# A change to a kernel

A Trainium2 kernel in raw Bass. Each change is traced through the code before it is run; then its result is given, and at the end why.

## The inputs

The reference program's inputs, by name, type and shape:

~~~text
x: float32 [4, 1024, 256]
ctx_768: float32 [4, 64, 192]
L0_xattn_Wq1: float32 [256, 1024]
L0_xattn_Wk1: float32 [256, 1024]
L0_xattn_Wv1: float32 [256, 1024]
L0_xattn_Wo1: float32 [1024, 256]
L0_xattn_bo1: float32 [256]
L0_xattn_Wq2: float32 [256, 1024]
L0_xattn_Wk2: float32 [192, 1024]
L0_xattn_Wv2: float32 [192, 1024]
L0_xattn_Wo2: float32 [1024, 256]
L0_xattn_bo2: float32 [256]
L0_xattn_Wp: float32 [256, 2048]
L0_xattn_bp: float32 [2048]
L0_xattn_W2: float32 [1024, 256]
L0_xattn_b2: float32 [256]
L0_xattn_g1: float32 [256]
L0_xattn_be1: float32 [256]
L0_xattn_g2: float32 [256]
L0_xattn_be2: float32 [256]
L0_xattn_g3: float32 [256]
L0_xattn_be3: float32 [256]
~~~

## The kernel

This version passes the check below. Parts that the changes do not touch are left out, as marked.

~~~python
from collections import namedtuple
from contextlib import ExitStack
import concourse.bass as bass
from concourse import mybir
from concourse.alu_op_type import AluOpType as ALU
F32 = mybir.dt.float32
F32R = mybir.dt.float32r
ACT = mybir.ActivationFunctionType
AX = mybir.AxisListType
PART = 128
BANK = 512
EPS = 1e-5
SEMAPHORES = """
# ... lines 14 to 20 stand in the diff
    sum_inverse oT_scaled x1_added x2_added soft_max soft_sub soft_sum soft_inverse p2T_v gated u_lo y_added
    ln_root ln_centred ln_rows_a hT_hi hT_full kv2_a wq2T_in keys2_a values2_a split_hi v_copied shift_in exponential oT_written sum_copied
    keys2_hi keys2_lo_v exp2_first exp2 p2T_a gelu u_hi
"""
Semaphores = namedtuple("Semaphores", SEMAPHORES.split())
class Waits:
    def __init__(self, engine):
        self.engine, self.seen = engine, {}
    def wait_ge(self, semaphore, value):
        if self.seen.get(semaphore.name, 0) < value:
            self.engine.wait_ge(semaphore, value)
            self.seen[semaphore.name] = value
def numbered(keys):
    return {key: i + 1 for i, key in enumerate(keys)}
def block_kernel(nc, x, ctx, Wq1, Wk1, Wv1, Wo1, bo1, Wq2, Wk2, Wv2, Wo2, bo2, Wp, bp, W2, b2,
                 g1, be1, g2, be2, g3, be3, out):
    B, N, DIM = x.shape
    M, CD = ctx.shape[1:]
    INNER = Wq1.shape[1]
    DH = 64
    HEADS = INNER // DH
    HB = HEADS // 2
    SCALE = DH ** -0.5
    FF = W2.shape[0]
    KT = DIM // PART
    PAIRS = HEADS // 2
    TILES = N // PART
    CHUNKS = N // BANK
    TPC = BANK // PART
# ... lines 50 to 62 left out
    ROUNDS = NC * TILES
    TERMS = ((0, 0), (0, 1), (1, 0))
    FIRST = ((0, 0),)
    stack = ExitStack()
    with stack:
        def sb(name, shape, dt=F32):
            return stack.enter_context(nc.sbuf_tensor(name, shape, dt))
        def ps(name, shape):
            return stack.enter_context(nc.psum_tensor(name, shape, F32))
        def overlay(*specs):
            with ExitStack() as scope:
                return [scope.enter_context(nc.sbuf_tensor(n, [PART, *shape], dt)) for n, shape, dt in specs]
        ident = sb("ident", [PART, PART])
        eps = sb("eps", [PART, 1])
        cols = sb("cols", [PART, 6, KT])
        bp_col = sb("bp_col", [PART, 2 * FT])
        rows = sb("rows", [PART, 3, DIM])
        xres = sb("xres", [PART, 2, TILES, DIM])
        hT = sb("hT", [PART, 2, KT, N], F32R)
        xn = sb("xn", [PART, TPC, DIM])
        stats = sb("stats", [PART, TILES, 6])
        mv1 = sb("mv1", [PART, TILES, 2])
        mv2 = sb("mv2", [PART, NT, 2])
        mv3 = sb("mv3", [PART, NT, 2])
        sd = sb("sd", [PART, NT])
        rs1 = sb("rs1", [PART, TILES])
        rs2 = sb("rs2", [PART, NT])
        rs3 = sb("rs3", [PART, NT])
# ... lines 91 to 98 stand in the diff
            ("acc", [2, 2, BANK], F32),
            ("qk1", [4, N], F32R),
            ("sums", [BANK], F32),
# ... lines 102 to 108 stand in the diff
            ("wv", [2, KT, BANK], F32R),
            ("wo1", [PAIRS, DIM], F32),
            ("pT_more", [PROBS - 4, 2, BANK], F32))
        qk = (qk0, qk1)
        (wkv2, wq2, wq2T, kv2, _, wo2, keys2) = overlay(
            ("wkv2", [2, 2, INNER], F32),
            ("wq2", [KT, INNER], F32),
            ("wq2T", [PAIRS, DIM], F32),
            ("kv2", [2, PAIRS, B * M], F32),
            ("kv2_rest", [8 * BANK], F32),
            ("wo2", [PAIRS, DIM], F32),
            ("keys2", [B, KT, INNER], F32))
        (_, ctx_sb, ctxT) = overlay(
            ("before_ctx", [18 * N], F32),
            ("ctx_sb", [2, CD], F32),
            ("ctxT", [2, B, M], F32))
        (values2,) = overlay(("values2", [B // 2, PAIRS, 2, DIM], F32))
        QF = 2 * FF // 4
        (wp0, wp1, wp2, wp3, _, crossB, w2, _, probs2, crossA, probs0, probs1, turned0, turned1, nmax2, lsum2, rsum2,
         _, turned2, valuesA, valuesB, _) = overlay(
            *((f"wp{q}", [2, KT, 2, QF // 2], F32R) for q in range(4)),
            ("oT_rest", [N], F32),
            ("crossB", [2, KT, INNER], F32R),
            ("w2", [2, FT, DIM], F32R),
            ("uT0_kept", [8 * N], F32),
            ("probs2", [N], F32),
            ("crossA", [2, KT, INNER], F32R),
            ("probs0", [N], F32),
# ... lines 137 to 146 left out
        (wp0_in, wp1_in, wp2_in, wp3_in, _, w2_in) = overlay(
# ... lines 148 to 152 left out
        (_, uT0, _, uT1, _, gate, _, u_full) = overlay(
# ... lines 154 to 166 left out
        PJ = ps("project", [PART, BANK])
        banks = {"S0a": SC[0][:, 0:BANK], "S0b": SC[0][:, BANK:], "S1a": SC[1][:, 0:BANK],
                 "S1b": SC[1][:, BANK:], "T0": FS[:, 0:BANK], "T1": FS[:, BANK:], "PV": PV[:, :], "PJ": PJ[:, :]}
# ... lines 170 to 208 left out
        CTX_BANKS = ("S0a", "S0b", "S1a", "S1b", "PV", "PJ")
# ... lines 210 to 214 left out
        def p_tile(R):
            n = R % PROBS
            return pT_first[:, n] if n < 4 else pT_more[:, n - 4]
# ... lines 218 to 222 left out
        def slot(q):
# ... lines 224 to 244 left out
            elif w < 3 and P + 1 < B * PAIRS:
                last = [("qk", P + 1, (2, 1, 3)[w])]
            elif w == 3 and P + 2 < B * PAIRS and p != PAIRS - 2:
# ... lines 248 to 252 left out
            return [(*job, f"T{n % 2}") for n, job in enumerate(jobs)] + [(*job, "PJ") for job in last]
# ... lines 254 to 261 left out
        def _(e):
            need = Waits(e)
            free = dict.fromkeys(banks, ((s.const, 0),))
# ... lines 265 to 269 left out
            def turn_half(key, k, bank):
                need.wait_ge(*rows_there(key))
                need.wait_ge(s.const, 2)
                bank_free(bank)
                for j in range(TPC):
                    last = e.transpose(banks[bank][:, j * PART:(j + 1) * PART],
                                       xn[:, j, k * PART:(k + 1) * PART], ident[:, :])
# ... lines 277 to 284 left out
            def context_turn():
                for a in range(2):
                    for k, rows_k in ((0, PART), (1, CREST)):
                        bank = f"T{k}"
                        need.wait_ge(s.ctx_loaded, 16)
                        need.wait_ge(s.const, 2)
                        bank_free(bank)
                        e.transpose(banks[bank][0:rows_k, 0:PART], ctx_sb[:, a, k * PART:k * PART + rows_k],
                                    ident[:, :]).then_inc(s.ctx_turned, 1)
                        free[bank] = ((s.ctx_copied, 2 * a + k + 1),)
            def context_product(n):
# ... lines 296 to 298 left out
                need.wait_ge(s.padded, 2)
# ... lines 300 to 306 left out
            def turn_wq2():
                for k in range(KT):
                    for h in range(PAIRS // 4):
# ... lines 310 to 312 left out
                        for j in range(4):
                            p = 4 * h + j
                            last = e.transpose(banks[bank][:, j * PART:(j + 1) * PART],
                                               wq2[:, k, p * PART:(p + 1) * PART], ident[:, :])
                        last.then_inc(s.wq2_turned, 1)
                        free[bank] = ((s.wq2T_in, 2 * k + h + 1),)
            def fold_keys(p):
# ... lines 320 to 322 left out
                for k in range(KT):
                    for head, bank in enumerate(fold_banks(p)):
                        r = slice(head * DH, (head + 1) * DH)
# ... lines 326 to 330 left out
            def fold_values(n):
# ... lines 332 to 334 left out
                for o in range(2):
                    p = 2 * half + o
                    need.wait_ge(*ctx_there(PAIRS + p))
                    for head, bank in enumerate(fold_banks(n + PAIRS)):
                        r = slice(head * DH, (head + 1) * DH)
# ... lines 340 to 344 left out
            def project_qk(P, u, bank="PJ"):
                kind, c = (1 if u < 2 else 0), u % 2
                need.wait_ge(s.wqk_split, 2 * (P + 1))
                normed((1, P // PAIRS * CHUNKS + c))
                bank_free(bank)
                for i, (w, h) in enumerate(TERMS):
                    for k in range(KT):
                        last = e.matmul(banks[bank], wqk[:, P % 2, w, kind, k, :],
# ... lines 353 to 355 left out
                free[bank] = ((s.split_lo, qk_of[P, u]),)
            def project_v(D, jt, bank="PJ"):
                need.wait_ge(s.wv_split, 2 * (D + 1))
                normed((1, D // GROUPS_B * CHUNKS + jt // TPC))
                bank_free(bank)
                for i, (h, w) in enumerate(TERMS):
                    for k in range(KT):
                        last = e.matmul(banks[bank], hT[:, h, k, jt * PART:(jt + 1) * PART], wv[:, w, k, :],
                                        start=(i == k == 0), stop=(i == 2 and k == KT - 1))
                last.then_inc(s.v_projected, 1)
                free[bank] = ((s.v_copied, TILES * D + jt + 1),)
            def first_score(C, i):
                P, c, t, half, head = C // CHUNKS, C % CHUNKS, i // 4, i // 2 % 2, i % 2
                n = 4 * TPC * C + i
                need.wait_ge(s.split_hi, qk_of[P, 2 + c])
                need.wait_ge(s.split_hi, qk_of[P, half])
                bank_free(f"T{head}")
                need.wait_ge(s.row_max, max(n - 1, 0))
                q0, r = c * BANK + t * PART, slice(head * DH, (head + 1) * DH)
                for m, (w, h) in enumerate(FIRST):
                    last = e.matmul(FS[:, head * BANK:(head + 1) * BANK], qk[P % 2][r, w, q0:q0 + PART],
                                    qk[P % 2][r, 2 + h, half * BANK:(half + 1) * BANK],
                                    start=(m == 0), stop=(m == len(FIRST) - 1))
                last.then_inc(s.first_scored, 1)
                first_used[0] = n + 1
            def pass_free():
                need.wait_ge(s.row_max, first_used[0])
            def turn_max(C, bank="PJ"):
# ... lines 384 to 392 stand in the diff
                P, c = C // CHUNKS, C % CHUNKS
                bank, r = SC[R % 2][:, head * BANK:(head + 1) * BANK], slice(head * DH, (head + 1) * DH)
                if part < len(TERMS):
                    for u in (2 + c, jt // TPC):
                        need.wait_ge(s.split_hi, qk_of[P, u])
                        need.wait_ge(s.split_lo, qk_of[P, u])
                    if part == 0:
                        bank_free(f"S{R % 2}" + "ab"[head])
                    h, w = TERMS[part]
                    queries, keys = slice(c * BANK, (c + 1) * BANK), slice(jt * PART, (jt + 1) * PART)
                    e.matmul(bank, qk[P % 2][r, 2 + h, keys], qk[P % 2][r, w, queries], start=(part == 0), stop=False)
                else:
                    need.wait_ge(s.shift_in, C + 1)
                    need.wait_ge(s.const, 8)
                    e.matmul(bank, pick[r, :], shift[r, C % 2, :], start=False, stop=True).then_inc(s.scored, 1)
                    free[f"S{R % 2}" + "ab"[head]] = ((s.exponential, R + 1),)
            def attend(R):
                C, jt = R // TILES, R % TILES
                D, p = C // (4 * CHUNKS), C // CHUNKS % 4
                need.wait_ge(s.v_copied, TILES * D + jt + 1)
                need.wait_ge(s.exponential, R + 1)
                if jt == 0:
                    bank_free("PV")
                for head in range(2):
                    c0 = p * PART + head * DH
                    last = e.matmul(PV[head * DH:(head + 1) * DH, :], vT[:, v_slot(D, jt), c0:c0 + DH],
                                    p_tile(R)[:, head, :], start=(jt == 0), stop=(jt == TILES - 1))
                last.then_inc(s.attended, 1)
                if jt == TILES - 1:
                    free["PV"] = ((s.oT_written, C + 1),)
            def sum_keys(C, bank="PJ"):
                need.wait_ge(s.probs_added, (TILES - 1) * (C + 1))
                need.wait_ge(s.const, 5)
                bank_free(bank)
                for head in range(2):
                    last = e.matmul(banks[bank][head * DH:(head + 1) * DH, :], ones[:, :], acc[:, C % 2, head, :],
# ... lines 429 to 431 left out
            def out1(b, t, bank="PJ"):
# ... lines 433 to 435 left out
                for p in range(PAIRS):
                    last = e.matmul(banks[bank][:, 0:DIM], oT[:, (PAIRS * b + p) % PRING, t * PART:(t + 1) * PART],
                                    wo1[:, p, :], start=(p == 0), stop=(p == PAIRS - 1))
                last.then_inc(s.out1_product, 1)
                free[bank] = ((s.x1_added, TILES * b + t + 1),)
            def whole_array(jobs):
                if jobs:
                    pass_free()
                for job in jobs:
                    if job[0] == "qk":
                        project_qk(*job[1:])
                    elif job[0] == "v":
                        project_v(*job[1:])
                    elif job[0] == "max":
                        turn_max(*job[1:])
                    elif job[0] == "out1":
                        out1(*job[1:])
                    else:
                        turn_half(*job[1:])
            def score2(i):
                j, half_n = i // TILES, i // TPC % 2
                for half in range(2):
# ... lines 458 to 460 left out
                    if j:
                        need.wait_ge(s.keys2_lo, KT * j)
# ... lines 463 to 473 left out
            def turn2(i):
                for half in range(2):
                    bank = f"T{half}"
                    need.wait_ge(s.scaled2, i + 1)
                    bank_free(bank)
                    for j in range(4):
                        p = half * 4 + j
                        last = e.transpose(banks[bank][:, j * PART:(j + 1) * PART],
                                           probs[i % 3][:, p * PART:(p + 1) * PART], ident[:, :])
                    last.then_inc(s.turned2, 1)
                    free[bank] = ((s.p2T_v if half else s.p2T_a, i + 1),)
            def out2(i):
                bank, j = ("PJ", "PV")[i % 2], i // TILES
# ... lines 487 to 495 left out
            def ffn_up(c, f):
                i = c * FT + f
                q, o = f * 4 // FT, f % (FT // 4) * PART
                for which, bank in ((1, ("S0a", "S1a")[f % 2]), (0, ("S0b", "S1b")[f % 2])):
                    normed((3, c))
                    need.wait_ge(s.ffn_split, 4 * (q + 1))
# ... lines 502 to 509 left out
            def ffn_down(c, j):
                bank = ("PV", "PJ")[j % 2]
                need.wait_ge(s.u_hi, FT * (c + 1))
                need.wait_ge(s.u_lo, FT * (c + 1))
                need.wait_ge(s.ffn_split, 16)
# ... lines 515 to 538 left out
            for q in range(SPELLS):
                passes, parts = first_pass(q), [0, 0]
                for n in range(20):
                    for head in range(2):
# ... lines 543 to 545 left out
                        elif passes:
# ... lines 547 to 559 left out
            for i in range(NT + 3):
# ... lines 561 to 566 left out
                if i % TPC in (2, 3) and CHUNKS <= i // TPC + 1 < NCH:
                    turn_half((2, i // TPC + 1), i % TPC - 2, ("PJ", "PV")[i % 2])
                if 3 <= i < NT:
                    out2(i - 3)
                if i < TILES:
                    out1(B - 1, i, ("PJ", "PV")[i % 2])
# ... lines 573 to 585 left out
        def _(e):
# ... lines 587 to 599 left out
            def negate_means(mv, b):
                need.wait_ge(s.ln_turned, KT * CHUNKS * b)
                e.tensor_scalar(negmean[:, :], mv, -1.0, None, ALU.mult).then_inc(s.ln_negated, 1)
            def ln_rows(key, root, src, mv, rs, slots=range(TPC)):
                need.wait_ge(s.ln_rstd, root)
                need.wait_ge(s.ln_turned, KT * turn_of[key])
                for j in slots:
                    e.tensor_scalar(xn[:, j, :], src(j), mv[:, j, 0:1], rs[:, j:j + 1],
                                    ALU.subtract, ALU.mult).then_inc(s.ln_rows, 1)
# ... lines 609 to 620 left out
            def turn_half(key, k, bank):
                hi, lo = (hT[:, w, k, key[1] % 2 * BANK:(key[1] % 2 + 1) * BANK] for w in range(2))
                need.wait_ge(s.hT_hi, turned_by(key, k))
                if (key, k) in full_v:
                    need.wait_ge(s.cols_loaded, 96)
                    which = key[0] - 1
                    e.tensor_scalar(banks[bank], banks[bank], cols[:, 2 * which, k:k + 1],
                                    cols[:, 2 * which + 1, k:k + 1], ALU.mult, ALU.add).then_inc(s.hT_full_v, 1)
# ... lines 629 to 646 left out
                    e.tensor_copy(kv2[:, n // PAIRS, n % PAIRS, :], banks[CTX_BANKS[n % 6]][:, 0:B * M]
                                  ).then_inc(s.kv2_v, 1)
            def fold_keys(p):
                need.wait_ge(s.keys2_product, p + 1)
                need.wait_ge(s.ctx_product, 2 * PAIRS)
                e.tensor_scalar(keys2[:, :, :, p * PART:p * PART + DH],
                                banks[fold_banks(p)[0]].rearrange("p (k b m) -> p b k m", k=KT, b=B), SCALE, None, ALU.mult
                                ).then_inc(s.keys2_v, 1)
            def fold_values(n):
                half, b2 = divmod(n, B // 2)
                need.wait_ge(s.values2_product, n + 1)
                need.wait_ge(s.keys2_product, PAIRS)
                e.tensor_copy(values2[:, b2, 2 * half:2 * half + 2, 0, :],
                              banks[fold_banks(n + PAIRS)[0]].rearrange("p (o n) -> p o n", o=2)).then_inc(s.values2_v, 1)
            def split_qk(P, u, bank="PJ"):
                kind, c = (1 if u < 2 else 0), u % 2
                span = slice(c * BANK, (c + 1) * BANK)
                need.wait_ge(s.split_hi, qk_of[P, u])
                hi, lo = (qk[P % 2][:, 2 * kind + w, span] for w in range(2))
                e.scalar_tensor_tensor(lo, banks[bank], SCALE if kind == 0 else 1.0, hi.bitcast(F32),
                                       ALU.mult, ALU.subtract).then_inc(s.split_lo, 1)
            def row_max(C, i):
                t, half, head = i // 4, i // 2 % 2, i % 2
                need.wait_ge(s.first_scored, 4 * TPC * C + i + 1)
                need.wait_ge(s.max_in, max(TPC * C + t - 1, 0))
                e.tensor_reduce(nmax[:, t % 2, half, head:head + 1], FS[:, head * BANK:(head + 1) * BANK], AX.X, ALU.max,
                                negate=True).then_inc(s.row_max, 1)
            def gather_max(C, t):
# ... lines 675 to 682 stand in the diff
                need.wait_ge(s.oT_scaled, C)
                e.reciprocal(inv[:, part], sums[:, part]).then_inc(s.sum_inverse, 1)
            def out1(b, t, bank="PJ"):
                need.wait_ge(s.out1_product, TILES * b + t + 1)
                need.wait_ge(s.bias_added, bias_of[1, TILES * b + t])
                e.tensor_tensor(xres[:, b % 2, t, :], banks[bank][:, 0:DIM], xres[:, b % 2, t, :], ALU.add
                                ).then_inc(s.x1_added, 1)
                need.wait_ge(s.x1_added, TILES * b + t + 1)
                ln_stats(xres[:, b % 2, t, :], mv2[:, TILES * b + t, :], (2, TILES * b + t))
            def whole_array(jobs):
                for job in jobs:
                    if job[0] == "qk":
# ... lines 695 to 700 stand in the diff
                hi, lo = (keys_hl[0][:, w, k, half * BANK:(half + 1) * BANK] for w in range(2))
                need.wait_ge(s.keys2_hi, k + 1)
                last = e.tensor_tensor(lo, lo.bitcast(F32), hi.bitcast(F32), ALU.subtract)
                if half:
                    last.then_inc(s.keys2_lo_v, 1)
            def soften2(i):
                P3 = probs[i % 3][:, :].rearrange("p (h m) -> p h m", h=HEADS)
                need.wait_ge(s.exp2, i + 1)
                e.tensor_reduce(lsum2[:, i % 2, HB:], P3[:, HB:], AX.X, ALU.add).then_inc(s.soft_sum, 1)
                need.wait_ge(s.soft_sum, i + 1)
                need.wait_ge(s.scaled2, max(i - 1, 0))
                e.reciprocal(rsum2[:, i % 2, :], lsum2[:, i % 2, :]).then_inc(s.soft_inverse, 1)
            def exponential2(i):
                s3 = SC[i % 2][:, :].rearrange("p (h m) -> p h m", h=HEADS)
                P3 = probs[i % 3][:, :].rearrange("p (h m) -> p h m", h=HEADS)
                nm = nmax2[:, i % 2, :]
                need.wait_ge(s.scored2, 2 * i + 2)
                if i >= 2:
                    need.wait_ge(s.exp2, i - 1)
                    need.wait_ge(s.soft_sub, i - 1)
                e.tensor_reduce(nm, s3, AX.X, ALU.max, negate=True).then_inc(s.soft_max, 1)
                if i % TPC in (2, 3) and CHUNKS <= i // TPC + 1 < NCH:
                    turn_half((2, i // TPC + 1), i % TPC - 2, ("PJ", "PV")[i % 2])
                need.wait_ge(s.soft_max, i + 1)
                need.wait_ge(s.turned2, 2 * (i - 2) if i >= 3 else 0)
                need.wait_ge(s.max_turned, NC)
                if i == 2:
                    need.wait_ge(s.oT_scaled, NC)
                e.tensor_tensor(P3[:, HB:], s3[:, HB:], nm[:, HB:].unsqueeze(2).to_broadcast([PART, HB, M]), ALU.add
# ... lines 730 to 735 left out
            def out2(i):
                need.wait_ge(s.out2_product, i + 1)
                need.wait_ge(s.bias_added, bias_of[2, i])
                rows_of = xf[:, i // TPC % 4, i % TPC, :]
                e.tensor_tensor(rows_of, banks[("PJ", "PV")[i % 2]][:, 0:DIM], rows_of, ALU.add
# ... lines 741 to 743 left out
            def ffn_up(c, f):
# ... lines 745 to 749 left out
                e.scalar_tensor_tensor(u_full[:, i % 3, :], banks[("S0b", "S1b")[f % 2]], bp_col[:, f:f + 1],
                                       gate[:, i % 4, :], ALU.add, ALU.mult).then_inc(s.gated, 1)
                need.wait_ge(s.u_hi, i + 1)
                need.wait_ge(s.gated, i + 1)
                need.wait_ge(s.down_product, TPC * (c - 1) if c >= 2 else 0)
                e.tensor_tensor(uT[c % 2][:, 1, f, :], u_full[:, i % 3, :], uT[c % 2][:, 0, f, :].bitcast(F32),
                                ALU.subtract).then_inc(s.u_lo, 1)
            def ffn_down(c, j):
                need.wait_ge(s.down_product, TPC * c + j + 1)
                need.wait_ge(s.bias3_added, c + 1)
                e.tensor_tensor(xf[:, c % 4, j, :], banks[("PV", "PJ")[j % 2]][:, 0:DIM], xf[:, c % 4, j, :],
                                ALU.add).then_inc(s.y_added, 1)
            e.memset(wkv2[CREST:PART, :, 1, :], 0.0).then_inc(s.padded, 1)
            e.memset(ctxT[CREST:PART, 1, :, :], 0.0).then_inc(s.padded, 1)
            context_turn()
            for n in range(2 * PAIRS):
                context_product(n)
                if n >= PAIRS:
                    stats1(0, n - PAIRS)
            ln_inverse(rs1[:, :], (1, 0))
            for c in range(CHUNKS):
                norm1(c)
                turn_norm((1, c))
                for p in range(PAIRS // 2):
                    fold_keys(PAIRS // 2 * c + p)
            for u, bank in zip((0, 2, 1, 3), CTX_BANKS):
                split_qk(0, u, bank)
            for n in range(PAIRS // 2 * (B // 2)):
                fold_values(n)
            for i in range(4 * TPC):
# ... lines 780 to 785 stand in the diff
                    row_max(C, i)
                for C, i in first_pass(q)[3::4]:
                    gather_max(C, i // 4)
                if q:
                    whole_array(job for job in slot(q - 1) if job[-1] == "PJ")
                C, parts = quarters(q)
                for quarter in parts:
                    invert_sums(C, quarter)
                if b + 1 < B and 10 <= qb < 10 + TILES:
                    stats1(b + 1, qb - 10)
                if qb == QB - 8:
                    if b + 1 < B:
                        ln_inverse(rs1[:, :], (1, b + 1))
                        negate_means(mv1[:, :, 0], b + 1)
                    else:
                        ln_inverse(rs2[:, 0:NT - TILES], (2, 0))
                        negate_means(mv2[:, TILES * ORDER[0]:TILES * (ORDER[0] + 1), 0], b + 1)
                if q in (SPELLS - 2, SPELLS - 1):
                    split_keys(q - SPELLS + 2, 0)
                    split_keys(q - SPELLS + 2, 1)
                whole_array(job for job in slot(q) if job[-1] != "PJ")
            for i in range(NT + 3):
                if 0 <= i - 1 < NT:
                    soften2(i - 1)
                if i >= NT:
                    out2(i - 3)
                if 0 <= i - 2 < NT:
                    turn2(i - 2)
# ... lines 814 to 817 left out
                if i < TILES:
                    out1(B - 1, i, ("PJ", "PV")[i % 2])
# ... lines 820 to 844 left out
        def _(e):
            need = Waits(e)
            def ln_root(var, root, stat):
                need.wait_ge(s.ln_agg, stat_of[stat])
                need.wait_ge(s.const, 3)
# ... lines 850 to 870 left out
            def hT_free(key):
# ... lines 872 to 876 left out
                elif norm == 2 and i < CHUNKS:
                    need.wait_ge(s.qk_projected, qk_of[PAIRS * B - 1, 2 + i])
                    need.wait_ge(s.v_projected, GROUPS * TILES)
                elif norm == 2:
                    need.wait_ge(s.scored2, 2 * TPC * (i - 1))
                elif norm == 3 and i < CHUNKS:
                    need.wait_ge(s.scored2, 2 * TPC * (NCH - 1 + i))
                elif norm == 3:
# ... lines 885 to 899 left out
            def context_product(n):
                if n % 2:
                    need.wait_ge(s.ctx_product, n + 1)
                    e.copy(kv2[:, n // PAIRS, n % PAIRS, :], banks[CTX_BANKS[n % 6]][:, 0:B * M]).then_inc(s.kv2_a, 1)
            def turn_wq2():
                for k in range(KT):
                    for h in range(PAIRS // 4):
                        need.wait_ge(s.wq2_turned, 2 * k + h + 1)
                        e.copy(wq2T[:, 4 * h:4 * h + 4, k * PART:(k + 1) * PART],
                               banks[f"T{(2 * k + h) % 2}"].rearrange("p (j n) -> p j n", j=4)).then_inc(s.wq2T_in, 1)
            def fold_keys(p):
                need.wait_ge(s.keys2_product, p + 1)
                need.wait_ge(s.ctx_product, 2 * PAIRS)
                e.activation(keys2[:, :, :, p * PART + DH:(p + 1) * PART],
                             banks[fold_banks(p)[1]].rearrange("p (k b m) -> p b k m", k=KT, b=B), ACT.Copy, scale=SCALE
                             ).then_inc(s.keys2_a, 1)
            def fold_values(n):
                half, b2 = divmod(n, B // 2)
                need.wait_ge(s.values2_product, n + 1)
                need.wait_ge(s.keys2_product, PAIRS)
                e.copy(values2[:, b2, 2 * half:2 * half + 2, 1, :],
                       banks[fold_banks(n + PAIRS)[1]].rearrange("p (o n) -> p o n", o=2)).then_inc(s.values2_a, 1)
            def split_qk(P, u, bank="PJ"):
                kind, c = (1 if u < 2 else 0), u % 2
                need.wait_ge(s.qk_projected, qk_of[P, u])
                if P >= 2:
                    need.wait_ge(s.scored, 4 * TILES * (P - 1))
                if P:
                    need.wait_ge(s.keys2_stored, 16)
                e.activation(qk[P % 2][:, 2 * kind, c * BANK:(c + 1) * BANK], banks[bank], ACT.Copy,
                             scale=SCALE if kind == 0 else 1.0).then_inc(s.split_hi, 1)
            def copy_v(D, jt, bank="PJ"):
                n = TILES * D + jt
                need.wait_ge(s.v_projected, n + 1)
                need.wait_ge(s.values2_product, PAIRS // 2 * (B // 2))
                if D:
                    need.wait_ge(s.keys2_stored, 16)
                if n >= VRING:
# ... lines 938 to 947 stand in the diff
                if R >= PROBS:
                    before = R - PROBS
                    need.wait_ge(s.attended, before + 1)
                    need.wait_ge(s.probs_added, (TILES - 1) * (before // TILES) + max(before % TILES, 1))
                e.activation(p_tile(R).rearrange("p h n -> p (h n)"), SC[R % 2][:, :], ACT.Exp
                             ).then_inc(s.exponential, 1)
            def write_oT(C):
                P, c = C // CHUNKS, C % CHUNKS
                need.wait_ge(s.attended, TILES * (C + 1))
                need.wait_ge(s.values2_stored, 16)
                if P >= PRING:
                    b = (P - PRING) // PAIRS
                    need.wait_ge(s.out1_product, TILES * b + TPC * (c + 1))
                e.copy(oT[:, P % PRING, c * BANK:(c + 1) * BANK], PV[:, :]).then_inc(s.oT_written, 1)
            def copy_sums(C, bank="PJ"):
                need.wait_ge(s.summed, C + 1)
                need.wait_ge(s.sum_inverse, 4 * C)
                e.copy(sums[:, :], banks[bank]).then_inc(s.sum_copied, 1)
            def whole_array(jobs):
                for job in jobs:
                    if job[0] == "qk":
# ... lines 969 to 976 stand in the diff
                hi, lo = (keys_hl[j % 2][:, w, k, :] for w in range(2))
                need.wait_ge(s.keys2_loaded, 16 * (j + 1))
                e.copy(hi, lo.bitcast(F32)).then_inc(s.keys2_hi, 1)
            def exponential2(i):
                s3 = SC[i % 2][:, :].rearrange("p (h m) -> p h m", h=HEADS)
                P3 = probs[i % 3][:, :].rearrange("p (h m) -> p h m", h=HEADS)
                nm, ls = nmax2[:, i % 2, :], lsum2[:, i % 2, :]
                need.wait_ge(s.soft_max, i + 1)
                need.wait_ge(s.turned2, 2 * (i - 2) if i >= 3 else 0)
                need.wait_ge(s.scored, 2 * ROUNDS)
                need.wait_ge(s.max_turned, NC)
                if i == 2:
                    need.wait_ge(s.oT_scaled, NC)
                need.wait_ge(s.soft_inverse, max(i - 1, 0))
                for h in range(HB):
                    last = e.activation(P3[:, h], s3[:, h], ACT.Exp, bias=nm[:, h:h + 1], accum_out=ls[:, h:h + 1])
                last.then_inc(s.exp2_first, 1)
                need.wait_ge(s.soft_sub, i + 1)
                e.activation(probs[i % 3][:, BANK:], probs[i % 3][:, BANK:], ACT.Exp).then_inc(s.exp2, 1)
            def turn2(i):
                need.wait_ge(s.turned2, 2 * i + 1)
                need.wait_ge(s.out2_product, max(i - 2, 0))
                e.copy(turned[i % 3][:, 0:4, :].rearrange("p j n -> p (j n)"), banks["T0"]).then_inc(s.p2T_a, 1)
            def ffn_up(c, f):
                i = c * FT + f
                need.wait_ge(s.up_product, 2 * i + 1)
                need.wait_ge(s.bp_loaded, 16)
                need.wait_ge(s.out2_product, NT - TILES)
                need.wait_ge(s.gated, i - 3 if i >= 4 else 0)
                e.activation(gate[:, i % 4, :], banks[("S0a", "S1a")[f % 2]], ACT.Gelu,
                             bias=bp_col[:, FT + f:FT + f + 1]).then_inc(s.gelu, 1)
                need.wait_ge(s.gated, i + 1)
                need.wait_ge(s.down_product, TPC * (c - 1) if c >= 2 else 0)
                if c == 1:
                    need.wait_ge(s.out2_product, NT)
                e.copy(uT[c % 2][:, 0, f, :], u_full[:, i % 3, :]).then_inc(s.u_hi, 1)
            for n in range(2 * PAIRS):
                context_product(n)
            ln_root(mv1[:, :, 1], (1, 0), (1, TILES - 1))
            turn_wq2()
            for c in range(CHUNKS):
                turn_norm((1, c))
                for p in range(PAIRS // 2):
                    fold_keys(PAIRS // 2 * c + p)
            for u, bank in zip((0, 2, 1, 3), CTX_BANKS):
                split_qk(0, u, bank)
            for n in range(PAIRS // 2 * (B // 2)):
# ... lines 1024 to 1030 stand in the diff
                exponential(4 * q)
                exponential(4 * q + 1)
                if qb == QB - 9 and b + 1 < B:
                    ln_root(mv1[:, :, 1], (1, b + 1), (1, TILES * (b + 2) - 1))
                if qb == QB - 9 and b + 1 == B:
                    ln_root(mv2[:, 0:NT - TILES, 1], (2, 0), (2, NT - TILES - 1))
                if qb in (QB - 7, QB - 5):
                    norm_chunk(next_norm(b, int(qb == QB - 5))[1])
                if q in (SPELLS - 3, SPELLS - 2):
                    split_keys(0, q - SPELLS + 3)
                exponential(4 * q + 2)
                exponential(4 * q + 3)
                if q and q % 2 == 0:
                    write_oT(q // 2 - 1)
                    copy_sums(q // 2 - 1, "T1")
                whole_array(slot(q))
            write_oT(NC - 1)
            for i in range(NT + 3):
                if 0 <= i - 2 < NT:
                    turn2(i - 2)
                if i % TPC in (2, 3) and CHUNKS <= i // TPC + 1 < NCH:
                    turn_half((2, i // TPC + 1), i % TPC - 2, ("PJ", "PV")[i % 2])
                if i < NT:
                    exponential2(i)
                if i == 0:
                    copy_sums(NC - 1, "T0")
                if i in (TPC, 2 * TPC):
                    ln_root(mv2[:, NT - TILES + i - TPC:NT - TILES + i, 1], (2, B - 2 + i // TPC),
# ... lines 1059 to 1073 left out
        def _(e):
            need = Waits(e)
            def split_weights(raw, hi, lo, semaphore, n):
                e.tensor_scalar(hi, raw, 1.0, 1.0, ALU.mult, ALU.mult).then_inc(semaphore, 1)
                need.wait_ge(semaphore, 2 * n + 1)
                e.tensor_tensor(lo, raw, hi.bitcast(F32), ALU.subtract).then_inc(semaphore, 1)
            def split_wqk(P):
# ... lines 1081 to 1083 left out
                split_weights(raw_qk[:, :, :, :].rearrange(flat), wqk[:, P % 2, 0].rearrange(flat),
                              wqk[:, P % 2, 1].rearrange(flat), s.wqk_split, P)
            def split_wv(D):
# ... lines 1087 to 1089 left out
                split_weights(raw_v[:, :, :].rearrange(flat), wv[:, 0].rearrange(flat), wv[:, 1].rearrange(flat),
                              s.wv_split, D)
            def add_bias1(i):
                b, t0 = i // CHUNKS, i % CHUNKS * TPC
                for t in range(t0, t0 + TPC):
                    need.wait_ge(*rows_there((1, i)))
                    need.wait_ge(s.rows_loaded, 48)
                    e.tensor_tensor(xres[:, b % 2, t, :], xres[:, b % 2, t, :], rows[:, 0, :], ALU.add
                                    ).then_inc(s.bias_added, 1)
            def add_bias2(i, slots):
                for j in slots:
                    need.wait_ge(*rows_there((2, i)))
                    e.tensor_tensor(xf[:, i % 4, j, :], xf[:, i % 4, j, :], rows[:, 1, :], ALU.add
                                    ).then_inc(s.bias_added, 1)
            def add_bias3(i):
                need.wait_ge(*rows_there((3, i)))
                need.wait_ge(s.rows_loaded, 48)
                e.tensor_tensor(xf[:, i % 4], xf[:, i % 4], rows[:, 2:3, :].to_broadcast([PART, TPC, DIM]), ALU.add
                                ).then_inc(s.bias3_added, 1)
            def add_probs(R):
                C, jt = R // TILES, R % TILES
                total = acc[:, C % 2]
                need.wait_ge(s.exponential, R + 1)
                if jt == 1:
                    need.wait_ge(s.keys2_stored, 16)
                    need.wait_ge(s.summed, max(C - 1, 0))
                    e.tensor_tensor(total, p_tile(R - 1), p_tile(R), ALU.add).then_inc(s.probs_added, 1)
                else:
                    need.wait_ge(s.probs_added, (TILES - 1) * C + jt - 1)
                    e.tensor_tensor(total, total, p_tile(R), ALU.add).then_inc(s.probs_added, 1)
            def scale_oT(C):
                there = oT[:, C // CHUNKS % PRING, C % CHUNKS * BANK:(C % CHUNKS + 1) * BANK]
                need.wait_ge(s.sum_inverse, 4 * (C + 1))
                need.wait_ge(s.oT_written, C + 1)
                e.tensor_tensor(there, there, inv[:, :], ALU.mult).then_inc(s.oT_scaled, 1)
            def scale2(i):
                P3 = probs[i % 3][:, :].rearrange("p (h m) -> p h m", h=HEADS)
                need.wait_ge(s.soft_inverse, i + 1)
                e.tensor_tensor(P3, P3, rsum2[:, i % 2, :].unsqueeze(2).to_broadcast([PART, HEADS, M]), ALU.mult
                                ).then_inc(s.scaled2, 1)
            def split_keys(j, k, half):
                hi, lo = (keys_hl[j % 2][:, w, k, half * BANK:(half + 1) * BANK] for w in range(2))
                need.wait_ge(s.keys2_hi, KT * j + k + 1)
                last = e.tensor_tensor(lo, lo.bitcast(F32), hi.bitcast(F32), ALU.subtract)
                if half:
                    last.then_inc(s.keys2_lo, 1)
            def split_ffn(n):
                q, f4 = n // 2, FT // 4
                need.wait_ge(s.wp_loaded, 16 * 8)
                need.wait_ge(s.w2_loaded, 16)
                if n % 2:
                    part = slice(q * f4, (q + 1) * f4)
                    split_weights(w2_in[:, 1, part], w2[:, 0, part], w2[:, 1, part], s.ffn_split, n)
                else:
                    split_weights(wp_in[q][:, 1], wp[q][:, 0], wp[q][:, 1], s.ffn_split, n)
            e.memset(ident[:, :], 0.0).then_inc(s.const, 1)
            need.wait_ge(s.const, 1)
# ... lines 1147 to 1158 stand in the diff
            split_wqk(1)
            for c in range(CHUNKS):
                add_bias1(c)
            for q in range(SPELLS):
                P, b, qb = q // 4, q // QB, q % QB
                if q >= 4 and q % 2 == 0:
                    scale_oT(q // 2 - 2)
                if q == SPELLS - 1:
                    scale_oT(NC - 2)
                for R in range(4 * q, 4 * q + 4):
                    if R % TILES:
                        add_probs(R)
                if q % 16 == 2 and q // 16 + 1 < GROUPS:
                    split_wv(q // 16 + 1)
                if q % 4 == 1 and P + 2 < B * PAIRS:
                    split_wqk(P + 2)
                if b + 1 < B and qb in (QB - 6, QB - 3):
                    add_bias1(CHUNKS * (b + 1) + (qb == QB - 3))
            add_bias2(0, range(TPC))
            for i in range(NT + 3):
                if i == 2:
                    scale_oT(NC - 1)
                if 0 <= i - 1 < NT:
                    scale2(i - 1)
                if i == 2:
                    add_bias2(1, range(TPC))
                if i % TPC in (2, 3) and CHUNKS <= i // TPC + 1 < NCH:
                    add_bias2(i // TPC + 1, (2 * (i % TPC) - 4, 2 * (i % TPC) - 3))
# ... lines 1187 to 1194 left out
        def _(e):
# ... lines 1196 to 1198 left out
            def load_wqk(P):
                need.wait_ge(s.wqk_split, 2 * P)
                for i, w in enumerate((Wq1, Wk1)):
                    e.dma_start(raw_qk[:, i], w.rearrange("(k p) n -> p k n", p=PART)[:, :, weights_of(P)]
                                ).then_inc(s.wqk_loaded, 16)
            def load_wv(D):
                c = D % GROUPS_B * BANK
                need.wait_ge(s.wv_split, 2 * D)
                e.dma_start(raw_v[:, :, :], Wv1.rearrange("(k p) n -> p k n", p=PART)[:, :, c:c + BANK]
# ... lines 1208 to 1212 left out
            def load_values2(j):
                b2, half = divmod(ORDER[j], 2)
                need.wait_ge(s.values2_stored, 16)
                for head in range(2):
                    e.dma_start(values[j % 2][head * DH:(head + 1) * DH, :, :],
# ... lines 1218 to 1237 left out
            for i, v in enumerate((bo1, bo2, b2)):
                e.dma_start(rows[:, i, :], v.rearrange("(a n) -> a n", a=1).to_broadcast([PART, DIM])
                            ).then_inc(s.rows_loaded, 16)
            load_wqk(1)
            e.dma_start(wo1[:, :, :], Wo1.rearrange("(q p) n -> p q n", p=PART)).then_inc(s.wo1_loaded, 16)
# ... lines 1243 to 1269 left out
            need.wait_ge(s.scored, 2 * ROUNDS - 4 * TILES)
            load_keys2(0)
            need.wait_ge(s.attended, ROUNDS)
            need.wait_ge(s.probs_added, (TILES - 1) * NC)
# ... lines 1274 to 1325 left out
~~~

## The check

Each version is built for the chip and then run in the instruction-level simulator with its race detector on. The run must end, and the outputs must be finite and agree with the reference within bounds. A version can fail by a data race, a semaphore race, a deadlock, NaN or inf, wrong values, a read of memory that it has not written, or a refusal by the build. The simulator fills memory that was never written with NaN and refuses most reads of bytes that still belong to an earlier tile.

## Change 1, to the kernel above

~~~diff
--- before.py
+++ after.py
@@ -14,7 +14,7 @@
     x_loaded0 x_loaded1 cols_loaded ctx_loaded wkv2_loaded0 wkv2_loaded1 wqk_loaded wv_loaded wq2_loaded wo2_loaded
     wo1_loaded rows_loaded bp_loaded keys2_stored values2_stored keys2_loaded values2_loaded wp_loaded w2_loaded
     xf_loaded0 xf_loaded1 xf_loaded2 xf_loaded3 x1_stored x2_stored y_stored
-    const padded wqk_split wv_split ffn_split probs_added bias_added bias3_added scaled2 keys2_lo
+    const mask_made padded wqk_split wv_split ffn_split probs_added bias_added bias3_added scaled2 keys2_lo
     ctx_turned ctx_product wq2_turned keys2_product values2_product ln_turned qk_projected v_projected first_scored
     max_turned scored attended summed out1_product scored2 turned2 out2_product up_product down_product
     ctx_copied kv2_v keys2_v values2_v ln_stats ln_agg ln_rstd ln_rows ln_negated hT_full_v hT_lo split_lo row_max max_in
@@ -91,8 +91,9 @@
         negmean = sb("negmean", [PART, TILES])
         nmax = sb("nmax", [PART, 2, 2, 2])
         pick = sb("pick", [PART, PART], F32R)
+        mask = sb("mask", [PART, TPC])
         ones = sb("ones", [PART, DH])
-        (oT, pT_first, vT, acc, qk1, sums, inv, qk0, shift, maxima, raw_qk, wqk, raw_v, wv, wo1, pT_more) = overlay(
+        (oT, pT_first, vT, acc, qk1, sums, inv, qk0, shift, maxima, _, raw_qk, wqk, raw_v, wv, wo1, pT_more) = overlay(
             ("oT", [PRING, N], F32),
             ("pT_first", [4, 2, BANK], F32),
             ("vT", [VRING, BANK], F32),
@@ -102,7 +103,8 @@
             ("inv", [BANK], F32),
             ("qk0", [4, N], F32R),
             ("shift", [2, BANK], F32R),
-            ("maxima", [2, TPC, PART], F32),
+            ("maxima", [2, PART], F32),
+            ("maxima_rest", [2 * (TPC - 1) * PART], F32),
             ("raw_qk", [2, KT, PART], F32),
             ("wqk", [2, 2, 2, KT, PART], F32R),
             ("raw_v", [KT, BANK], F32),
@@ -384,9 +386,7 @@
                 need.wait_ge(s.max_in, TPC * (C + 1))
                 need.wait_ge(s.const, 2)
                 bank_free(bank)
-                for t in range(TPC):
-                    last = e.transpose(banks[bank][:, t * PART:(t + 1) * PART], maxima[:, C % 2, t, :], ident[:, :])
-                last.then_inc(s.max_turned, 1)
+                e.transpose(banks[bank][:, 0:PART], maxima[:, C % 2, :], ident[:, :]).then_inc(s.max_turned, 1)
                 free[bank] = ((s.shift_in, C + 1),)
             def score(R, part, head):
                 C, jt = R // TILES, R % TILES
@@ -675,8 +675,15 @@
                 need.wait_ge(s.row_max, 4 * (TPC * C + t + 1))
                 need.wait_ge(s.max_turned, max(C - 1, 0))
                 need.wait_ge(s.const, 8)
-                e.tensor_reduce(maxima[:, C % 2, t, :].rearrange("p (h n) -> p h n", h=2)[:, :, 0],
+                e.tensor_reduce(maxima[:, C % 2, :].rearrange("p (h n) -> p h n", h=2)[:, :, t],
                                 nmax[:, t % 2].rearrange("p i h -> p h i"), AX.X, ALU.min).then_inc(s.max_in, 1)
+            def make_shift(C, bank="PJ"):
+                need.wait_ge(s.max_turned, C + 1)
+                need.wait_ge(s.mask_made, 1)
+                need.wait_ge(s.scored, max(2 * TILES * (C - 1), 0))
+                e.tensor_tensor(shift[:, C % 2, :].rearrange("p (t n) -> p t n", t=TPC),
+                                banks[bank][:, 0:PART].unsqueeze(1).to_broadcast([PART, TPC, PART]),
+                                mask[:, :].unsqueeze(2).to_broadcast([PART, TPC, PART]), ALU.mult).then_inc(s.shift_in, 1)
             def invert_sums(C, quarter):
                 part = slice(quarter * BANK // 4, (quarter + 1) * BANK // 4)
                 need.wait_ge(s.sum_copied, C + 1)
@@ -695,6 +702,8 @@
                         split_qk(*job[1:])
                     elif job[0] == "out1":
                         out1(*job[1:])
+                    elif job[0] == "max":
+                        make_shift(*job[1:])
                     elif job[0] == "ln":
                         turn_half(*job[1:])
             def split_keys(k, half):
@@ -780,6 +789,7 @@
                 row_max(0, i)
                 if i % 4 == 3:
                     gather_max(0, i // 4)
+            make_shift(0)
             for q in range(SPELLS):
                 b, qb = q // QB, q % QB
                 for C, i in first_pass(q):
@@ -938,10 +948,6 @@
                     D0, jt0 = divmod(n - VRING, TILES)
                     need.wait_ge(s.attended, (4 * CHUNKS * (D0 + 1) - 1) * TILES + jt0 + 1)
                 e.copy(vT[:, v_slot(D, jt), :], banks[bank]).then_inc(s.v_copied, 1)
-            def copy_shift(C, bank="PJ"):
-                need.wait_ge(s.max_turned, C + 1)
-                need.wait_ge(s.scored, max(2 * TILES * (C - 1), 0))
-                e.copy(shift[:, C % 2, :], banks[bank]).then_inc(s.shift_in, 1)
             def exponential(R):
                 need.wait_ge(s.scored, 2 * R + 2)
                 need.wait_ge(s.values2_product, PAIRS // 2 * (B // 2))
@@ -969,8 +975,6 @@
                         split_qk(*job[1:])
                     elif job[0] == "v":
                         copy_v(*job[1:])
-                    elif job[0] == "max":
-                        copy_shift(*job[1:])
                     elif job[0] == "ln":
                         turn_half(*job[1:])
             def split_keys(j, k):
@@ -1024,7 +1028,6 @@
                 fold_values(n)
             for i in range(2 * TPC):
                 copy_v(0, i, ("S0a", "S0b", "S1a", "S1b")[i % 4])
-            copy_shift(0)
             for q in range(SPELLS):
                 b, qb = q // QB, q % QB
                 norm_chunk = norm1 if b + 1 < B else norm2
@@ -1147,12 +1150,14 @@
             e.affine_select(out=ident[:, :], in_=ident[:, :], compare_op=ALU.not_equal, fill=1.0, base=0,
                             pattern=[[-1, PART]], channel_multiplier=1).then_inc(s.const, 1)
             e.memset(eps[:, :], EPS).then_inc(s.const, 1)
-            e.memset(maxima[:, :, :, :], 0.0).then_inc(s.const, 1)
+            e.memset(maxima[:, :, :], 0.0).then_inc(s.const, 1)
             e.memset(ones[:, :], 1.0).then_inc(s.const, 1)
             e.memset(pick[:, :].bitcast(F32), 0.0).then_inc(s.const, 1)
             need.wait_ge(s.const, 6)
             for r in (0, DH):
-                e.memset(pick[r:r + 1, :].bitcast(F32), 1.0).then_inc(s.const, 1)
+                e.memset(pick[r:r + TPC, :].bitcast(F32), 1.0).then_inc(s.const, 1)
+            need.wait_ge(s.const, 8)
+            e.tensor_tensor(mask[:, :], ident[:, 0:TPC], ident[:, DH:DH + TPC], ALU.add).then_inc(s.mask_made, 1)
             need.wait_ge(s.const, 8)
             split_wqk(0)
             split_wv(0)
~~~

### Trace

1. Hunks in order.
 - Semaphore list: `mask_made` is added.
 - Allocations: `mask` [128, TPC] F32 is new. In the overlay `maxima` shrinks to [2, PART], followed by `maxima_rest`.
 - `turn_max`: one transpose into columns 0:128 of the bank.
 - `gather_max`: now writes column t of each head's 64-column half.
 - `make_shift` is new on the Vector queue. It reads PSUM and `mask`, writes `shift` and increments `shift_in`.
 - Vector `whole_array` gains the "max" case, and `make_shift(0)` follows the prologue pass.
 - Scalar loses `copy_shift`, its "max" case and its prologue call.
 - GpSimd: `maxima` memset over three dims, `pick` rows r:r+TPC set to 1, a wait on const 8, then the `mask` sum.

2. Sizes. The folds, turns and pools give BANK = 512, TPC = 4, DH = 64, KT = 2, PAIRS = 8, TILES = 8 and CHUNKS = 2. Old `maxima` is 2*4*128 = 1024 words. New is 2*128 + 2*3*128 = 256 + 768 = 1024 words, so `raw_qk` and everything behind it keep their offsets. The unpacking has 16 names for 16 specs, then 17 for 17. `mask` adds 16 bytes per partition. The SBUF total cannot be formed from the printed lines.

3. Algebra of the first trip. `gather_max(0, t)` writes `[:, :, t]` of the "p (h n)" view, shape [128, 2], at columns t and 64+t. The input `nmax[:, t % 2]` viewed "p h i" is [128, 2, 2], reduced over X to [128, 2], so shapes agree. After four trips, columns 0..3 and 64..67 hold the negated maxima and the rest hold zeros from the memset. The transpose puts tile t of head h on partition 64h+t, with the query index along the columns.

4. `mask[r, t] = ident[r, t] + ident[r, 64+t]`, which is 1 for r = t and r = 64+t, else 0. So `shift[64h+t', t*128+n]` is the value of (h, t, n) when t' = t, and 0 otherwise. Rows 4..63 and 68..127 are 0*0. The final score matmul takes `pick[r, :]` over head h's 64 rows, whose first four rows are ones: the sum over t' leaves exactly one nonzero term. Is any old row-0-only assumption left? `pick` was 1 on rows 0 and 64 and is now 1 on 0..3 and 64..67, matching. The result equals the old shift, tile by tile.

5. Could a zero factor meet NaN? The transpose covers all 128 columns of `maxima[:, C % 2, :]`, and `e.memset(maxima[:, :, :], 0.0)` covers both parities. `gather_max` waits const 8, so the memset cannot come later than a gather. `maxima_rest` is never read. The product reads only bank columns 0:128, all written by this transpose.

6. GpSimd constants. Increments: ident 1, affine 2, eps 3, maxima 4, ones 5, pick 6, two row memsets 7 and 8. `need.wait_ge(s.const, 8)` stands before the mask sum. The Trainium skill (GPSIMD Engine Reference) warns that consecutive Pool instructions are no barrier between cores; this semaphore wait closes the read of `ident`. The later identical wait emits nothing because `seen` holds 8, and it protects nothing that the first does not. Vector waits `mask_made` 1 before reading `mask`, and it has a single increment.

7. Operand rules for `make_shift`. Output is [128, 4, 128] F32R in SBUF, four bytes per element. in0 is PSUM broadcast over t, in1 is SBUF `mask` broadcast over n. Only one tensor input comes from PSUM, within the limit given by the Trainium skill (PSUM — Partial Sum Buffer). The Vector queue already writes F32R halves through `tensor_tensor`. The `pick` memsets start at partitions 0 and 64 with four rows.

8. Buffer reuse of `shift`. The removed block carried `max_turned >= C+1` and `scored >= 2*TILES*(C-1)`; both stand in `make_shift`. C = 0 and 1: zero. C = 2: 16, all scores of chunk 0. C = 3: 32, chunks 0 and 1, so parity 1 is free. Last C = NC-1: 16*(NC-2), chunks through NC-3. Readers wait `shift_in >= C+1`, now incremented by Vector only, once per C.

9. Did Scalar's earlier waits protect the first write of `shift` from overlay tenants? Scalar ran it after `copy_v`, which waits on `values2_product`. Vector runs it after its `fold_values` loop, which waits for the same count. The second overlay ends at 4096+2048+2048+4096+4096+2048+8192 = 26624 words. Vector and Scalar write `qk0` for P = 0 with no `keys2_stored` wait, while P >= 1 has one; `shift` lies behind `qk0`, and `maxima` behind it is memset at start. No new tenant conflict shows. At the end, loads and `exponential2` go by scored, attended or max_turned counts. The tensor queue had to see `shift_in` before those last scores.

10. PSUM. `free[bank] = ((s.shift_in, C + 1),)` still names the reader's completion, so the next tensor write into that bank waits for Vector. `maxima` parity reuse: `gather_max(C, t)` waits `max_turned >= C-1`, the transpose of C-2, as one increment per C remains.

11. Could Vector now block itself? It runs PJ jobs of `slot(q-1)` only after `row_max` of spell q. A "max" on PJ needed at the start of q+1 would hang: the tensor queue would wait on `shift_in` while Vector waits on `first_scored`. Which bank does "max" get? Part of `slot` is left out. The printed branch gives PJ the single job `("qk", P + 1, (2, 1, 3)[w])` for w < 3. Chunk 0 is done in the prologue and each later chunk has two spells, so a max is due in odd spells, w = 1 and 3. At w = 1 PJ holds the qk job, so the max is among the T0/T1 jobs, which Vector handles in the same spell via `slot(q) if job[-1] != "PJ"`. For w = 3 and the boundary branches, the lines are not printed.

12. Middle trip, q = 5: tensor issues its spell, then the max turn for chunk 3. Vector before that point waits on row maxima of q = 5, `split_hi` from slot 4, `sum_copied` from Scalar at q = 4, and `oT_scaled` from GpSimd at an even spell no later than q. None needs tensor work of q = 6. Near the end, `split_keys` needs `keys2_hi`; Scalar makes it from SPELLS-3 on, after a load gated on `2*ROUNDS - 4*TILES`, complete before that spell. No cycle.

13. Prologue: `make_shift(0)` waits for `turn_max(0)`. Scalar formerly waited for that turn before any exponential, so the turn needs no exponential. Earlier `project_v` calls need only `copy_v`, which Scalar can still run. The exact place of `turn_max(0)` in the tensor prologue is left out; its own waits need only `max_in` 4, already issued by Vector.

14. Weighing. Values, zeros, waits and space offsets all agree. The riskiest new access is Vector's write of `shift[:, C % 2, :]`, closed by `need.wait_ge(s.scored, max(2 * TILES * (C - 1), 0))`. What remains is the unseen job order and 16 bytes of space. The forecast is a pass.

Verdict before the run: it passes the check (chance of passing: 87 in 100).

### Result

The version passed the check. It also gave the right result on a Trainium2 chip.

## Why change 1 passed

A near version failed with a data race:

~~~text
RaceCondition: Serialization hazard (Pool instruction with Q7 core 0 writing SBUF partitions 64-79 then Pool instruction with Q7 core 4 writing SBUF partitions 64-79): the earlier instruction is Pool instruction #13 and engine Pool is only synchronized with Pool instructions through #11 when the current instruction issues; two Q7 cores both reading, or both writing, the same 16 SBUF partitions at the same time can corrupt data and hang the Pool engine (seen on trn2 hardware). Make the Pool engine wait for the earlier instruction's completion before it issues the current one.
Earlier instruction:
[cut]
~~~

From that version to this one:

~~~diff
--- before.py
+++ after.py
@@ -1157,4 +1157,5 @@
             for r in (0, DH):
                 e.memset(pick[r:r + TPC, :].bitcast(F32), 1.0).then_inc(s.const, 1)
+            need.wait_ge(s.const, 8)
             e.tensor_tensor(mask[:, :], ident[:, 0:TPC], ident[:, DH:DH + TPC], ALU.add).then_inc(s.mask_made, 1)
             need.wait_ge(s.const, 8)
~~~

The easiest place to break is the GpSimd set-up. `e.memset(pick[r:r + TPC, :].bitcast(F32), 1.0)` with r = DH starts at partition 64. A Pool instruction's cores are counted from its operand's start partition, so core 0 writes 64 to 67, inside block 64-79. The next compute instruction writes `mask[:, :]` from partition 0, and there core 4 owns 64-79. The tensors differ, but both cores write the same 16 partitions.

The near version lacked `need.wait_ge(s.const, 8)` between the two. Its message names core 0 and then core 4, both writing 64-79, with Pool synchronized only through #11. Likely #11 is the full `pick` memset, covered by `need.wait_ge(s.const, 6)`, and #13 is the memset at DH. The eighth `const` increment belongs to that memset, so the added wait orders the pair. The rule comes from the message.

In the kernel before the change, the `const` 8 wait ahead of `split_wqk(0)` stood directly after the row memsets and protected them from the next full-width work. The mask sum was inserted ahead of it and needed a wait of its own. No chip run of the near version is shown; the message says the hazard was seen on trn2 hardware.

The trace in hindsight. The forecast was right, but its reasons missed the real risk. Step 6 reached the deciding line and gave it a false job: "this semaphore wait closes the read of `ident`". `need.wait_ge(s.const, 6)` already covers both `ident` writes, increments 1 and 2; the value 8 adds the two row memsets. Step 7 noted starts 0 and 64 without counting cores. Step 13, "need only `copy_v`", is false: `project_v` also waits on `wv_split` and through `normed`. Its "its own waits need only `max_in` 4" is false too: `turn_max` also has `need.wait_ge(s.const, 2)` and `bank_free(bank)`. Step 14 names the `shift` write as "the riskiest new access"; the mask sum was riskier.

Steps 11 to 13 rested on left-out job order. The pass settles that no deadlock arises in the checked run and that the 16 added bytes fit.

To carry over. When a Pool compute instruction is inserted next to one that starts at another partition, count the Q7 cores from each operand's start; if different cores touch the same 16 partitions, even in different tensors, look for a wait on the earlier one's completion between them.
